# Whole-row accumulation of group 1 in its own PSUM banks, with the layer-0 products moved into the psS and psX banks

A Trainium2 kernel in raw Bass, reviewed for correctness before it was run.

## The reference

~~~python
import numpy as np
import jax
import jax.numpy as jnp
def _softmax(x, axis=-1):
    return jax.nn.softmax(x, axis=axis)
def _gelu(x):
    return jax.nn.gelu(x, approximate=True)
def _silu(x):
    return jax.nn.silu(x)
def _sigmoid(x):
    return jax.nn.sigmoid(x)
def _layernorm(x, axis=-1, eps=1e-05):
    m = jnp.mean(x, axis=axis, keepdims=True)
    v = jnp.var(x, axis=axis, keepdims=True)
    return (x - m) / jnp.sqrt(v + eps)
def _scatter_add(tgt, idx, src, axis=0):
    return tgt.at[idx].add(src)
def _segment_sum(src, seg, n):
    return jax.ops.segment_sum(src, seg, n)
kernel_name = 'mk_adj_resnorm_d2_adj_r2_5184ae'
def setup_inputs(seed: int=0):
    np.random.seed(seed)
    _w = jnp.asarray
    def _rec_inputs():
        import jax
        import jax.numpy as jnp
        _gk = jax.random.key(seed)
        x = -0.0002928 + 1 * jax.random.normal(jax.random.fold_in(_gk, 1), (4096, 256), jnp.float32)
        _a = jax.random.bernoulli(jax.random.fold_in(_gk, 2), 0.000976562, (4096, 4096))
        adj = _a.astype(jnp.int32)
        return (x, adj)
    x, adj = _rec_inputs()
    def _L0_gnn_setup():
        import jax, jax.numpy as jnp
        import numpy as np
        N = 4096
        D_IN = 256
        D_OUT = 256
        key = jax.random.key(seed)
        k1, k2, k3, k4 = jax.random.split(key, 4)
        node_feats = jax.random.normal(k1, (N, D_IN), dtype=jnp.float32)
        adj_matrix = jax.random.randint(k2, (N, N), 0, 2, dtype=jnp.int32)
        w_self = jax.random.normal(k3, (D_OUT, D_IN), dtype=jnp.float32) * D_IN ** (-0.5)
        w_neigh = jax.random.normal(k4, (D_OUT, D_IN), dtype=jnp.float32) * D_IN ** (-0.5)
        return {'node_feats': node_feats, 'adj_matrix': adj_matrix, 'w_self': w_self, 'w_neigh': w_neigh}
    _L0_gnn_all = _L0_gnn_setup()
    _L0_gnn_in = {k: v for k, v in _L0_gnn_all.items() if k in ('w_self', 'w_neigh')}
    del _L0_gnn_all
    def _L1_gnn_setup():
        import jax, jax.numpy as jnp
        import numpy as np
        N, D_IN, D_OUT = (4096, 256, 256)
        key = jax.random.key(seed)
        ks = jax.random.split(key, 8)
        scale_in = 1.0 / np.sqrt(D_IN)
        scale_cat = 1.0 / np.sqrt(2 * D_OUT)
        return {'x': jax.random.normal(ks[0], (N, D_IN), dtype=jnp.float32), 'adj': jax.random.randint(ks[1], (N, N), 0, 2, dtype=jnp.int32), 'W_self': jax.random.uniform(ks[2], (D_IN, D_OUT), jnp.float32, -scale_in, scale_in), 'b_self': jax.random.uniform(ks[3], (D_OUT,), jnp.float32, -scale_in, scale_in), 'W_nb': jax.random.uniform(ks[4], (D_IN, D_OUT), jnp.float32, -scale_in, scale_in), 'b_nb': jax.random.uniform(ks[5], (D_OUT,), jnp.float32, -scale_in, scale_in), 'W_comb': jax.random.uniform(ks[6], (2 * D_OUT, D_OUT), jnp.float32, -scale_cat, scale_cat), 'b_comb': jax.random.uniform(ks[7], (D_OUT,), jnp.float32, -scale_cat, scale_cat)}
    _L1_gnn_all = _L1_gnn_setup()
    _L1_gnn_in = {k: v for k, v in _L1_gnn_all.items() if k in ('W_self', 'b_self', 'W_nb', 'b_nb', 'W_comb', 'b_comb')}
    del _L1_gnn_all
    return {'x': x, 'adj': adj, 'L0_gnn_w_self': _L0_gnn_in['w_self'], 'L0_gnn_w_neigh': _L0_gnn_in['w_neigh'], 'L1_gnn_W_self': _L1_gnn_in['W_self'], 'L1_gnn_b_self': _L1_gnn_in['b_self'], 'L1_gnn_W_nb': _L1_gnn_in['W_nb'], 'L1_gnn_b_nb': _L1_gnn_in['b_nb'], 'L1_gnn_W_comb': _L1_gnn_in['W_comb'], 'L1_gnn_b_comb': _L1_gnn_in['b_comb']}
def reference(x, adj, L0_gnn_w_self, L0_gnn_w_neigh, L1_gnn_W_self, L1_gnn_b_self, L1_gnn_W_nb, L1_gnn_b_nb, L1_gnn_W_comb, L1_gnn_b_comb):
    import jax
    import jax.numpy as jnp
    def _L0_gnn_ref(node_feats, adj_matrix, w_self, w_neigh):
        import jax, jax.numpy as jnp
        import numpy as np
        N = 4096
        D_IN = 256
        D_OUT = 256
        adj_f = adj_matrix.astype(node_feats.dtype)
        s = adj_f @ node_feats[:, 0]
        has_neigh = jnp.sum(adj_matrix, axis=1) > 0
        s = jnp.where(has_neigh, s, jnp.zeros_like(s))
        neigh_term = s[:, None] * jnp.sum(w_neigh, axis=1)[None, :]
        return jax.nn.relu(node_feats @ w_self.T + neigh_term)
    def _L1_gnn_ref(x, adj, W_self, b_self, W_nb, b_nb, W_comb, b_comb):
        import jax, jax.numpy as jnp
        import numpy as np
        N, D_IN, D_OUT = (4096, 256, 256)
        mask = (adj > 0).astype(x.dtype)
        deg = jnp.sum(mask, axis=1, keepdims=True)
        agg = mask @ x / jnp.maximum(deg, 1.0)
        self_f = x @ W_self + b_self
        nb_f = agg @ W_nb + b_nb
        combined = jnp.concatenate([self_f, nb_f], axis=-1)
        out = combined @ W_comb + b_comb
        return jax.nn.relu(out)
    x = _layernorm(x + _L0_gnn_ref(x, adj, L0_gnn_w_self, L0_gnn_w_neigh), axis=-1)
    x = _layernorm(x + _L1_gnn_ref(x, adj, L1_gnn_W_self, L1_gnn_b_self, L1_gnn_W_nb, L1_gnn_b_nb, L1_gnn_W_comb, L1_gnn_b_comb), axis=-1)
    return x
_drawn_inputs = setup_inputs
def setup_inputs(seed=0):
    import zlib
    import numpy as np
    out = dict(_drawn_inputs(seed))
    spreads = {}
    factors = {'L1_gnn_b_self': 6.279, 'L1_gnn_b_nb': 5.302, 'L1_gnn_b_comb': 3.203}
    for name, (base, spread) in spreads.items():
        noise = np.random.default_rng([zlib.crc32(name.encode()), seed]).standard_normal(out[name].shape)
        drawn = base * np.exp(spread * noise) if base else spread * noise
        out[name] = jnp.asarray(drawn.astype(out[name].dtype))
    for name, factor in factors.items():
        out[name] = (out[name] * factor).astype(out[name].dtype)
    return out
~~~

## The kernel before

This version passed the check below.

~~~python
from contextlib import ExitStack
import concourse.bass as bass
from concourse import mybir
from concourse.alu_op_type import AluOpType as ALU
ACT = mybir.ActivationFunctionType
F32 = mybir.dt.float32
F16 = mybir.dt.float16
BF16 = mybir.dt.bfloat16
FP8 = mybir.dt.float8e4
I32 = mybir.dt.int32
U8 = mybir.dt.uint8
P = 128
N = 4096
D = 256
DH = D // P
IW = 512
GROUPS = N // IW
TPG = IW // P
JT = N // P
CT = 2
CHUNKS = JT // CT
SLOTS = 4
AHEAD = CHUNKS // 2
SCALE = 2.0 ** 11
EPS = 1e-5
ONE_FP8 = 56.0
SREP = 32
BN = 6
def build(nc, adjT, xtile, xT, xcol, w0T, wnT, wsT, wbT, wc, bcol, bcomb, ident_d, comb_d, sel_d, out):
    with ExitStack() as ctx:
        def sb(name, shape, dt):
            return ctx.enter_context(nc.sbuf_tensor(name, shape, dt))
        def sem(name):
            return ctx.enter_context(nc.semaphore(name))
        mask = sb("mask", [P, GROUPS * JT * IW], U8)
        mask8 = mask[:, :].bitcast(FP8)
        part32 = mask[:, :].bitcast(F32)
        ROW32 = JT * IW // 4
        x1hl = sb("x1hl", [P, JT * 2 * D], F16)
        ARENA = 8192
        arena = sb("arena", [P, ARENA], F32)
        SLOTW = CT * IW
        stage = [arena[:, k * SLOTW:(k + 1) * SLOTW].bitcast(I32) for k in range(SLOTS)]
        GD = TPG * D
        x0 = arena[:, SLOTS * SLOTW:SLOTS * SLOTW + GD]
        x0T = arena[:, SLOTS * SLOTW + GD:SLOTS * SLOTW + 2 * GD]
        x1s = arena[:, SLOTS * SLOTW + 2 * GD:SLOTS * SLOTW + 3 * GD]
        aggT = [arena[:, k * DH * IW:(k + 1) * DH * IW] for k in range(2)]
        x1f = [arena[:, 2 * GD + k * GD:3 * GD + k * GD] for k in range(2)]
        z = [arena[:, 4 * GD + k * GD:5 * GD + k * GD] for k in range(2)]
        x1T = arena[:, 6 * GD:7 * GD]
        selfb = [arena[:, 7 * GD + k * D:7 * GD + (k + 1) * D] for k in range(2)]
        w0 = sb("w0", [P, DH * D], F32)
        wself = sb("wself", [P, DH * D], F32)
        wnb = sb("wnb", [P, DH * D], F32)
        wnsum = sb("wnsum", [P, D], F32)
        bias3 = sb("bias3", [3, D], BF16)
        ones3 = sb("ones3", [3, P], BF16)
        ident = sb("ident", [P, P], F32)
        comb = sb("comb", [P, 2], F32)
        xs = sb("xs", [P, JT * SREP], BF16)
        xc = sb("xc", [P, JT], F32)
        srow = sb("srow", [P, IW], F32)
        sdeg = sb("sdeg", [P, 2 * TPG], F32)
        scol = sb("scol", [P, TPG], F32)
        dmax = sb("dmax", [P, TPG], F32)
        rdeg = sb("rdeg", [P, JT], F32)
        stats = sb("stats", [P, TPG * BN], F32)
        mv = sb("mv", [P, TPG * 2], F32)
        ve = sb("ve", [P, TPG], F32)
        sd = sb("sd", [P, TPG], F32)
        r0 = sb("r0", [P, TPG], F32)
        rt = sb("rt", [P, TPG], F32)
        rstd = sb("rstd", [P, TPG], F32)
        raw = x1hl[:, 12 * 2 * D:].bitcast(F32)
        wn_r = raw[:, 0:DH * D]
        ws_r = raw[:, DH * D:2 * DH * D]
        wb_r = raw[:, 2 * DH * D:3 * DH * D]
        wc_r = raw[:, 3 * DH * D:5 * DH * D]
        bc_r = raw[:, 5 * DH * D:5 * DH * D + 12]
        ones_r = raw[:, 5 * DH * D + 12:5 * DH * D + 12 + P]
        bcomb_r = raw[0:3, 6 * DH * D:6 * DH * D + D]
        bsum = raw[0:3, 6 * DH * D + D:6 * DH * D + 2 * D]
        brem = raw[0:3, 7 * DH * D:7 * DH * D + D]
        bacc = raw[0:3, 7 * DH * D + D:7 * DH * D + 2 * D]
        sel = raw[0:3, 8 * DH * D:8 * DH * D + 3]
        bpart = x1hl[0:3, 10 * 2 * D:10 * 2 * D + D].bitcast(BF16)
        xrem = raw[:, 9 * DH * D:9 * DH * D + JT]
        def ps(name, banks):
            return ctx.enter_context(nc.psum_tensor(name, [P, banks * 512], F32))
        acc0 = ps("acc0", 2)
        work = ps("work", 2)
        fin = ps("fin", 2)
        psS = ps("psS", 1)
        psX = ps("psX", 1)
        names = """bias_steps bsum_ready xc_in wn_in ident_in const_in b_in raw_in adj0 adj1 adj2 adj3 x0_in x0T_in ones_set xs_ready
            wprod_ready wprod_taken bias_ready mask_ready l0_ready s_ready srow_ready comb_ready
            comb_taken scol_ready guard_in rdeg_ready pre_ready u_ready st_ready mv_ready ve_ready sd_ready
            r_steps rstd_ready x1s_ready hi_ready lo_ready sum_ready part_ready acc0_ready
            x1f_ready xt_ready x1T_ready agg_ready sum2_ready fin_ready selfb_ready v_ready z_ready st2_ready
            mv2_ready ve2_ready sd2_ready r2_steps rstd2_ready out_ready out_done0 out_done1 prep dmax_ready""".split()
        S = {n: sem(n) for n in names}
        adj_in = [S["adj%d" % k] for k in range(SLOTS)]
        out_done = [S["out_done%d" % k] for k in range(2)]
        block = ctx.enter_context(nc.Block())
        @block.sync
        def _(sp):
            def load(chunk, slot):
                sp.dma_start(stage[slot], adjT[bass.ds(chunk, 1), :, :].rearrange("c p n -> p (c n)")
                             ).then_inc(adj_in[slot], 16)
            for s in range(SLOTS):
                load(s, s)
            with sp.Fori(1, GROUPS * CHUNKS // SLOTS) as m:
                for s in range(SLOTS):
                    sp.wait_ge(S["mask_ready"], m * SLOTS + (s + 1 - SLOTS))
                    load(m * SLOTS + s, s)
            for n, g in enumerate(FINAL_ORDER):
                sp.wait_ge(S["out_ready"], TPG * (n + 1))
                sp.dma_start(out[g], z[n % 2]).then_inc(out_done[n % 2], 16)
            for b in range(2):
                sp.wait_ge(out_done[b], 16 * (GROUPS // 2))
        @block.gpsimd
        def _(pool):
            steps = [0]
            def step(ins):
                steps[0] += 1
                ins.then_inc(S["bias_steps"], 1)
                pool.wait_ge(S["bias_steps"], steps[0])
            pool.wait_ge(S["b_in"], 32)
            pool.wait_ge(S["bsum_ready"], 1)
            step(nc.gpsimd.tensor_tensor(brem, bsum, bcomb_r, ALU.add))
            step(nc.gpsimd.tensor_scalar(brem, brem, SCALE, None, ALU.mult))
            step(nc.gpsimd.tensor_copy(bpart, brem))
            step(nc.gpsimd.tensor_scalar(bacc, bpart, sel[:, 0:1], None, ALU.mult))
            for m in range(1, 3):
                step(nc.gpsimd.tensor_tensor(brem, brem, bpart, ALU.subtract))
                step(nc.gpsimd.tensor_copy(bpart, brem))
                step(nc.gpsimd.tensor_scalar(bsum, bpart, sel[:, m:m + 1], None, ALU.mult))
                step(nc.gpsimd.tensor_tensor(bacc, bacc, bsum, ALU.add))
            nc.gpsimd.tensor_copy(bias3[:, :], bacc).then_inc(S["bias_ready"], 1)
            for n, g in enumerate(FINAL_ORDER):
                if n == 0:
                    pool.wait_ge(S["lo_ready"], JT)
                if n >= 2:
                    pool.wait_ge(S["z_ready"], TPG * (n - 1))
                    pool.wait_ge(S["xt_ready"], 2 * (n - 1))
                for k in range(TPG):
                    o = (g * TPG + k) * 2 * D
                    nc.gpsimd.tensor_tensor(x1f[n % 2][:, k * D:(k + 1) * D], x1hl[:, o:o + D],
                                            x1hl[:, o + D:o + 2 * D], ALU.add).then_inc(S["x1f_ready"], 1)
        @block.scalar
        def _(act):
            act.dma_start(xc[:, :], xcol).then_inc(S["xc_in"], 16)
            act.dma_start(w0[:, :], w0T).then_inc(S["const_in"], 16)
            act.dma_start(x0T, xT[0]).then_inc(S["x0T_in"], 16)
            act.dma_start(wn_r, wnT).then_inc(S["wn_in"], 16)
            act.dma_start(comb[:, :], comb_d).then_inc(S["const_in"], 16)
            act.dma_start(x0, xtile[0]).then_inc(S["x0_in"], 16)
            act.wait_ge(S["wprod_ready"], 1)
            nc.scalar.copy(wnsum[:, :], acc0[:, 0:D]).then_inc(S["wprod_taken"], 1)
            def weights():
                act.wait_ge(S["mask_ready"], CHUNKS - SLOTS)
                act.dma_start(ws_r, wsT).then_inc(S["raw_in"], 16)
                act.dma_start(wb_r, wbT).then_inc(S["raw_in"], 16)
                act.dma_start(wc_r, wc).then_inc(S["raw_in"], 16)
                act.dma_start(bc_r, bcol).then_inc(S["raw_in"], 16)
                act.dma_start(bcomb_r, bcomb).then_inc(S["b_in"], 16)
                act.dma_start(sel, sel_d).then_inc(S["b_in"], 16)
                act.dma_start(ident[:, :], ident_d).then_inc(S["ident_in"], 16)
            def folded():
                act.wait_ge(S["wprod_ready"], 2)
                nc.scalar.copy(wself[:, :], work[:, 0:DH * D]).then_inc(S["wprod_taken"], 1)
                act.wait_ge(S["wprod_ready"], 3)
                nc.scalar.copy(wnb[:, :], work[:, 512:512 + DH * D]).then_inc(S["wprod_taken"], 1)
                act.wait_ge(S["wprod_ready"], 4)
                nc.scalar.copy(bsum, psX[0:3, 0:D]).then_inc(S["bsum_ready"], 1)
            def partial(g):
                act.wait_ge(S["sum_ready"], g)
                nc.scalar.copy(part32[:, bass.ds(g * ROW32, DH * IW)], work[:, :]).then_inc(S["part_ready"], 1)
            def layer0(g):
                act.wait_ge(S["s_ready"], g + 1)
                nc.scalar.copy(srow[:, :], psS[:, :]).then_inc(S["srow_ready"], 1)
                act.wait_ge(S["ve_ready"], g + 1)
                nc.scalar.activation(sd[:, :], ve[:, :], ACT.Sqrt).then_inc(S["sd_ready"], 1)
                for k in range(TPG):
                    act.wait_ge(S["x1s_ready"], g * TPG + k + 1)
                    nc.scalar.copy(x1hl[:, bass.ds((g * TPG + k) * 2 * D, D)],
                                   x1s[:, k * D:(k + 1) * D]).then_inc(S["hi_ready"], 1)
            def next_xT(g):
                act.wait_ge(S["l0_ready"], g + 1)
                act.dma_start(x0T, xT[bass.ds(g + 1, 1)].rearrange("c p n -> p (c n)")
                              ).then_inc(S["x0T_in"], 16)
            def next_x(g):
                act.wait_ge(S["x1s_ready"], TPG * g + TPG)
                act.dma_start(x0, xtile[bass.ds(g + 1, 1)].rearrange("c p n -> p (c n)")
                              ).then_inc(S["x0_in"], 16)
            weights()
            next_xT(0)
            layer0(0)
            next_x(0)
            folded()
            next_xT(1)
            layer0(1)
            next_x(1)
            act.wait_ge(S["bias_ready"], 1)
            with act.Fori(2, GROUPS - 1) as g:
                partial(g - 1)
                next_xT(g)
                layer0(g)
                next_x(g)
            partial(GROUPS - 2)
            layer0(GROUPS - 1)
            def transposed(n):
                for h in range(2):
                    act.wait_ge(S["xt_ready"], 2 * n + h + 1)
                    if n >= 1 and h == 0:
                        act.wait_ge(S["fin_ready"], TPG * n)
                    if n == 0 and h == 0:
                        act.wait_ge(S["lo_ready"], JT)
                    bank = psS if h == 0 else psX
                    nc.scalar.copy(x1T[:, h * 512:(h + 1) * 512], bank[:, :]).then_inc(S["x1T_ready"], 1)
            def self_parts(n):
                for k in range(TPG):
                    t = n * TPG + k
                    act.wait_ge(S["fin_ready"], t + 1)
                    if t >= 2:
                        act.wait_ge(S["v_ready"], t - 1)
                    nc.scalar.copy(selfb[t % 2], fin[:, (t % 2) * 512 + D:(t % 2) * 512 + 2 * D]
                                   ).then_inc(S["selfb_ready"], 1)
                act.wait_ge(S["ve2_ready"], n + 1)
                nc.scalar.activation(sd[:, :], ve[:, :], ACT.Sqrt).then_inc(S["sd2_ready"], 1)
            for n in range(GROUPS):
                transposed(n)
                self_parts(n)
        @block.vector
        def _(dve):
            nc.vector.memset(xs[:, :], 0.0).then_inc(S["prep"], 1)
            nc.vector.memset(ones3[:, :], 1.0).then_inc(S["ones_set"], 1)
            nc.vector.memset(ones_r, 1.0).then_inc(S["ones_set"], 1)
            xsv = xs[:, :].rearrange("p (j c) -> p c j", c=SREP)
            dve.wait_ge(S["xc_in"], 16)
            dve.wait_ge(S["prep"], 1)
            nc.vector.tensor_copy(xsv[:, 0, :], xc[:, :]).then_inc(S["prep"], 1)
            dve.wait_ge(S["prep"], 2)
            nc.vector.tensor_tensor(xc[:, :], xc[:, :], xsv[:, 0, :], ALU.subtract).then_inc(S["prep"], 1)
            dve.wait_ge(S["prep"], 3)
            nc.vector.tensor_copy(xsv[:, 1, :], xc[:, :]).then_inc(S["prep"], 1)
            dve.wait_ge(S["prep"], 4)
            nc.vector.tensor_tensor(xc[:, :], xc[:, :], xsv[:, 1, :], ALU.subtract).then_inc(S["prep"], 1)
            dve.wait_ge(S["prep"], 5)
            nc.vector.tensor_copy(xsv[:, 2, :], xc[:, :]).then_inc(S["xs_ready"], 1)
            nc.vector.memset(xsv[:, 3, :], 1.0).then_inc(S["xs_ready"], 1)
            def to_mask(g, c):
                slot = c % SLOTS
                dve.wait_ge(adj_in[slot], g * (16 * CHUNKS // SLOTS) + 16 * (c // SLOTS + 1))
                nc.vector.tensor_scalar(mask[:, bass.ds(g * (JT * IW) + c * CT * IW, CT * IW)], stage[slot],
                                        0.0, ONE_FP8, ALU.is_gt, ALU.mult).then_inc(S["mask_ready"], 1)
            def degrees(g):
                dve.wait_ge(S["comb_ready"], g + 1)
                nc.vector.tensor_copy(sdeg[:, :], psX[:, 0:2 * TPG]).then_inc(S["comb_taken"], 1)
                dve.wait_ge(S["comb_taken"], g + 1)
                sv = sdeg[:, :].rearrange("p (k c) -> p c k", c=2)
                nc.vector.scalar_tensor_tensor(out=scol[:, :], in0=sv[:, 1, :], scalar=0.0, in1=sv[:, 0, :],
                                               op0=ALU.is_gt, op1=ALU.mult).then_inc(S["scol_ready"], 1)
                nc.vector.tensor_scalar(dmax[:, :], sv[:, 1, :], 1.0, None, ALU.max).then_inc(S["dmax_ready"], 1)
            def pre_act(g, k):
                if k == 0:
                    dve.wait_ge(S["l0_ready"], g + 1)
                    dve.wait_ge(S["scol_ready"], g + 1)
                nc.vector.scalar_tensor_tensor(out=x1s[:, k * D:(k + 1) * D], in0=wnsum[:, :],
                                               scalar=scol[:, k:k + 1], in1=fin[:, k * D:(k + 1) * D],
                                               op0=ALU.mult, op1=ALU.add).then_inc(S["pre_ready"], 1)
            def residual(g, k):
                if k == 0:
                    dve.wait_ge(S["x0_in"], g * 16 + 16)
                dve.wait_ge(S["pre_ready"], g * TPG + k + 1)
                nc.vector.scalar_tensor_tensor(out=x0[:, k * D:(k + 1) * D], in0=x1s[:, k * D:(k + 1) * D],
                                               scalar=0.0, in1=x0[:, k * D:(k + 1) * D],
                                               op0=ALU.max, op1=ALU.add).then_inc(S["u_ready"], 1)
            def halves(src, k, value, count, done):
                dve.wait_ge(value, count)
                nc.vector.bn_stats(stats[:, k * BN:(k + 1) * BN], src).then_inc(done, 1)
            def moments(last):
                for k in range(TPG):
                    nc.vector.bn_aggr(mv[:, 2 * k:2 * k + 2], stats[:, k * BN:(k + 1) * BN]).then_inc(last, 1)
            var = mv[:, :].rearrange("p (k c) -> p c k", c=2)[:, 1, :]
            def epsilon(g, eps, mv_s, ve_s):
                dve.wait_ge(mv_s, g * TPG + TPG)
                nc.vector.tensor_scalar(ve[:, :], var, eps, None, ALU.add).then_inc(ve_s, 1)
            def inv_std(g, gain, sd_s, steps, done):
                dve.wait_ge(sd_s, g + 1)
                nc.vector.reciprocal(r0[:, :], sd[:, :]).then_inc(steps, 1)
                dve.wait_ge(steps, g * 4 + 1)
                nc.vector.tensor_tensor(rt[:, :], r0[:, :], r0[:, :], ALU.mult).then_inc(steps, 1)
                dve.wait_ge(steps, g * 4 + 2)
                nc.vector.tensor_tensor(rt[:, :], rt[:, :], ve[:, :], ALU.mult).then_inc(steps, 1)
                dve.wait_ge(steps, g * 4 + 3)
                nc.vector.tensor_scalar(rt[:, :], rt[:, :], -0.5, 1.5, ALU.mult, ALU.add).then_inc(steps, 1)
                dve.wait_ge(steps, g * 4 + 4)
                nc.vector.scalar_tensor_tensor(out=rstd[:, :], in0=r0[:, :], scalar=gain, in1=rt[:, :],
                                               op0=ALU.mult, op1=ALU.mult).then_inc(done, 1)
            def high_low(g, k):
                dve.wait_ge(S["hi_ready"], g * TPG + k + 1)
                o = (g * TPG + k) * 2 * D
                nc.vector.tensor_tensor(x1hl[:, bass.ds(o + D, D)], x1s[:, k * D:(k + 1) * D],
                                        x1hl[:, bass.ds(o, D)], ALU.subtract).then_inc(S["lo_ready"], 1)
            def normalise(k):
                nc.vector.tensor_scalar(x1s[:, k * D:(k + 1) * D], x0[:, k * D:(k + 1) * D],
                                        mv[:, 2 * k:2 * k + 1], rstd[:, k:k + 1], ALU.subtract, ALU.mult
                                        ).then_inc(S["x1s_ready"], 1)
            def group(g, following):
                for c in range(AHEAD, CHUNKS):
                    to_mask(g, c)
                degrees(g)
                for k in range(TPG):
                    pre_act(g, k)
                    if following is not None and k % 2 == 1:
                        to_mask(following, k // 2)
                for k in range(TPG):
                    residual(g, k)
                for k in range(TPG):
                    halves(x0[:, k * D:(k + 1) * D], k, S["u_ready"], g * TPG + k + 1, S["st_ready"])
                    if following is not None and k % 2 == 1:
                        to_mask(following, 2 + k // 2)
                dve.wait_ge(S["dmax_ready"], g + 1)
                dve.wait_ge(S["st_ready"], g * TPG + TPG)
                nc.vector.reciprocal(rdeg[:, bass.ds(g * TPG, TPG)], dmax[:, :]).then_inc(S["rdeg_ready"], 1)
                moments(S["mv_ready"])
                epsilon(g, EPS, S["mv_ready"], S["ve_ready"])
                if following is not None:
                    to_mask(following, 4)
                inv_std(g, SCALE, S["sd_ready"], S["r_steps"], S["rstd_ready"])
                dve.wait_ge(S["rstd_ready"], g + 1)
                for k in range(TPG):
                    normalise(k)
                if following is not None:
                    to_mask(following, 5)
                for k in range(TPG):
                    high_low(g, k)
                if following is not None:
                    to_mask(following, 6)
                    to_mask(following, 7)
            for c in range(AHEAD):
                to_mask(0, c)
            dve.wait_ge(S["wprod_taken"], 1)
            with dve.Fori(0, GROUPS - 1) as g:
                group(g, g + 1)
            group(GROUPS - 1, None)
            def gather(n, g):
                if n >= 2:
                    dve.wait_ge(S["fin_ready"], TPG * (n - 1))
                if g == GROUPS - 1:
                    dve.wait_ge(S["sum_ready"], g)
                    dve.wait_ge(S["lo_ready"], JT)
                    nc.vector.tensor_copy(aggT[n % 2], work[:, :]).then_inc(S["agg_ready"], 1)
                elif g == 0:
                    dve.wait_ge(S["acc0_ready"], 1)
                    nc.vector.tensor_copy(aggT[n % 2], acc0[:, :]).then_inc(S["agg_ready"], 1)
                else:
                    dve.wait_ge(S["sum2_ready"], g)
                    dve.wait_ge(S["part_ready"], g)
                    bank = work if g % 2 else acc0
                    nc.vector.tensor_tensor(aggT[n % 2], bank[:, :], part32[:, g * ROW32:g * ROW32 + DH * IW],
                                            ALU.add).then_inc(S["agg_ready"], 1)
            def layer1(n, g):
                zn = z[n % 2]
                if n >= 2:
                    dve.wait_ge(out_done[n % 2], 16 * (n // 2))
                for k in range(TPG):
                    t = n * TPG + k
                    dve.wait_ge(S["selfb_ready"], t + 1)
                    if t == 0:
                        dve.wait_ge(S["rdeg_ready"], GROUPS)
                    nc.vector.scalar_tensor_tensor(
                        out=zn[:, k * D:(k + 1) * D], in0=fin[:, (t % 2) * 512:(t % 2) * 512 + D],
                        scalar=rdeg[:, g * TPG + k:g * TPG + k + 1], in1=selfb[t % 2],
                        op0=ALU.mult, op1=ALU.add).then_inc(S["v_ready"], 1)
                    dve.wait_ge(S["v_ready"], t + 1)
                    dve.wait_ge(S["x1f_ready"], t + 1)
                    nc.vector.scalar_tensor_tensor(
                        out=zn[:, k * D:(k + 1) * D], in0=zn[:, k * D:(k + 1) * D], scalar=0.0,
                        in1=x1f[n % 2][:, k * D:(k + 1) * D], op0=ALU.max, op1=ALU.add
                    ).then_inc(S["z_ready"], 1)
                for k in range(TPG):
                    halves(zn[:, k * D:(k + 1) * D], k, S["z_ready"], n * TPG + k + 1, S["st2_ready"])
                dve.wait_ge(S["st2_ready"], n * TPG + TPG)
                moments(S["mv2_ready"])
            def layer1_norm(n):
                zn = z[n % 2]
                epsilon(n, EPS * SCALE * SCALE, S["mv2_ready"], S["ve2_ready"])
                inv_std(n, 1.0, S["sd2_ready"], S["r2_steps"], S["rstd2_ready"])
                dve.wait_ge(S["rstd2_ready"], n + 1)
                for k in range(TPG):
                    nc.vector.tensor_scalar(zn[:, k * D:(k + 1) * D], zn[:, k * D:(k + 1) * D],
                                            mv[:, 2 * k:2 * k + 1], rstd[:, k:k + 1], ALU.subtract, ALU.mult
                                            ).then_inc(S["out_ready"], 1)
            gather(0, FINAL_ORDER[0])
            gather(1, FINAL_ORDER[1])
            for n, g in enumerate(FINAL_ORDER):
                layer1(n, g)
                layer1_norm(n)
                if n + 2 < GROUPS:
                    gather(n + 2, FINAL_ORDER[n + 2])
        @block.tensor
        def _(pe):
            mm = nc.tensor.matmul
            def fold(dst, lhs, rhs0):
                for h in range(DH):
                    for m in range(DH):
                        last = mm(dst[:, h * D:(h + 1) * D], lhs[:, m * D + h * P:m * D + (h + 1) * P],
                                  wc_r[:, (rhs0 + m) * D:(rhs0 + m + 1) * D], start=(m == 0), stop=(m == DH - 1))
                last.then_inc(S["wprod_ready"], 1)
            pe.wait_ge(S["ones_set"], 2)
            pe.wait_ge(S["wn_in"], 16)
            for m in range(DH):
                last = mm(acc0[:, 0:D], ones_r, wn_r[:, m * D:(m + 1) * D], start=(m == 0), stop=(m == DH - 1))
            last.then_inc(S["wprod_ready"], 1)
            def folds():
                pe.wait_ge(S["raw_in"], 64)
                fold(work[:, 0:512], ws_r, 0)
                fold(work[:, 512:1024], wb_r, DH)
                pe.wait_ge(S["comb_taken"], 1)
                for m in range(2 * DH):
                    last = mm(psX[0:3, 0:D], bc_r[:, 3 * m:3 * m + 3], wc_r[:, m * D:(m + 1) * D],
                              start=(m == 0), stop=(m == 2 * DH - 1))
                last.then_inc(S["wprod_ready"], 1)
            def layer0_products(g):
                pe.wait_ge(S["x0T_in"], 16 * (g + 1))
                if g == 0:
                    pe.wait_ge(S["const_in"], 32)
                else:
                    pe.wait_ge(S["pre_ready"], TPG * g)
                for k in range(TPG):
                    for h in range(DH):
                        last = mm(fin[:, k * D:(k + 1) * D], x0T[:, h * IW + k * P:h * IW + (k + 1) * P],
                                  w0[:, h * D:(h + 1) * D], start=(h == 0), stop=(h == DH - 1))
                last.then_inc(S["l0_ready"], 1)
            def neighbour_sums(g, first, end):
                if g == 0 and first == 0:
                    pe.wait_ge(S["xs_ready"], 2)
                elif first == 0:
                    pe.wait_ge(S["srow_ready"], g)
                for j in range(first, end):
                    if j % CT == 0:
                        pe.wait_ge(S["mask_ready"], g * CHUNKS + j // CT + 1)
                    q = j % 4 * SREP
                    last = mm(psS[q:q + SREP, :], xs[:, j * SREP:(j + 1) * SREP],
                              mask8[:, (g * JT + j) * IW:(g * JT + j + 1) * IW],
                              start=(j < 4), stop=(j >= JT - 4), tile_position=(0, q))
                if end == JT:
                    last.then_inc(S["s_ready"], 1)
            def columns(g):
                pe.wait_ge(S["srow_ready"], g + 1)
                if g == 1:
                    pe.wait_ge(S["bsum_ready"], 1)
                elif g >= 2:
                    pe.wait_ge(S["comb_taken"], g)
                for k in range(TPG):
                    last = mm(psX[:, 2 * k:2 * k + 2], srow[:, k * P:(k + 1) * P], comb[:, :],
                              start=True, stop=True)
                last.then_inc(S["comb_ready"], 1)
            def aggregate(dst, g, j, start, stop):
                for part in range(2):
                    for h in range(DH):
                        o = (j * 2 + part) * D + h * P
                        last = mm(dst[:, h * IW:(h + 1) * IW], x1hl[:, o:o + P],
                                  mask8[:, (g * JT + j) * IW:(g * JT + j + 1) * IW],
                                  start=(start and part == 0), stop=(stop and part == 1))
                return last
            layer0_products(0)
            neighbour_sums(0, 0, AHEAD * CT)
            for g in range(GROUPS):
                neighbour_sums(g, AHEAD * CT, JT)
                if g == 0:
                    columns(0)
                if g == 1:
                    pe.wait_ge(S["wprod_taken"], 3)
                elif g >= 2:
                    pe.wait_ge(S["part_ready"], g - 1)
                for j in range(TPG * g):
                    if j == TPG // 2:
                        columns(g)
                    aggregate(work, g, j, j == 0, False)
                if g == 0:
                    folds()
                if g + 1 < GROUPS:
                    layer0_products(g + 1)
                    neighbour_sums(g + 1, 0, AHEAD * CT)
                if g >= 1:
                    for k in range(TPG):
                        pe.wait_ge(S["lo_ready"], TPG * g + k + 1)
                        last = aggregate(work, g, TPG * g + k, False, k == TPG - 1)
                    last.then_inc(S["sum_ready"], 1)
                else:
                    pe.wait_ge(S["wprod_taken"], 1)
                for k in range(TPG):
                    pe.wait_ge(S["lo_ready"], TPG * g + k + 1)
                    j = TPG * g + k
                    last = aggregate(acc0, 0, j, j == 0, j == JT - 1)
            last.then_inc(S["acc0_ready"], 1)
            def turn_x1(n):
                for h in range(2):
                    bank = psS if h == 0 else psX
                    if n >= 1:
                        pe.wait_ge(S["x1T_ready"], 2 * (n - 1) + h + 1)
                    elif h == 1:
                        pe.wait_ge(S["comb_taken"], GROUPS)
                    pe.wait_ge(S["x1f_ready"], TPG * n + 2 * h + 2)
                    for q in range(4):
                        k, f = 2 * h + q // 2, q % 2
                        last = nc.tensor.transpose(bank[:, q * P:(q + 1) * P],
                                                   x1f[n % 2][:, k * D + f * P:k * D + (f + 1) * P], ident[:, :])
                    last.then_inc(S["xt_ready"], 1)
            def layer1_products(n):
                pe.wait_ge(S["agg_ready"], n + 1)
                if n == 0:
                    pe.wait_ge(S["bias_ready"], 1)
                for k in range(TPG):
                    t = n * TPG + k
                    b = (t % 2) * 512
                    if t >= 2:
                        pe.wait_ge(S["v_ready"], t - 1)
                    else:
                        pe.wait_ge(S["pre_ready"], TPG * GROUPS)
                    for h in range(DH):
                        mm(fin[:, b:b + D], aggT[n % 2][:, h * IW + k * P:h * IW + (k + 1) * P],
                           wnb[:, h * D:(h + 1) * D], start=(h == 0), stop=(h == DH - 1))
                    mm(fin[:, b + D:b + 2 * D], ones3[:, :], bias3[:, :], start=True, stop=False)
                    if k % 2 == 0:
                        pe.wait_ge(S["x1T_ready"], 2 * n + k // 2 + 1)
                    for h in range(DH):
                        last = mm(fin[:, b + D:b + 2 * D], x1T[:, (2 * k + h) * P:(2 * k + h + 1) * P],
                                  wself[:, h * D:(h + 1) * D], start=False, stop=(h == DH - 1))
                    last.then_inc(S["fin_ready"], 1)
            pe.wait_ge(S["ident_in"], 16)
            turn_x1(0)
            layer1_products(0)
            for g in range(1, GROUPS - 1):
                turn_x1(g)
                pe.wait_ge(S["agg_ready"], g)
                for j in range(TPG * (g + 1), JT):
                    last = aggregate(work if g % 2 else acc0, g, j, j == TPG * (g + 1), j == JT - 1)
                last.then_inc(S["sum2_ready"], 1)
                layer1_products(g)
            turn_x1(GROUPS - 1)
            layer1_products(GROUPS - 1)
FINAL_ORDER = [GROUPS - 1] + list(range(GROUPS - 1))
def kernel(**inputs):
    import numpy as _np
    import concourse.bacc as _bacc
    from concourse import mybir as _mybir
    from concourse.bass_utils import run_bass_kernel_spmd as _run
    a = {k: _np.asarray(v) for k, v in inputs.items()}
    x = a["x"]
    rows = lambda w, t: w.reshape(t, P, -1).transpose(1, 0, 2).reshape(P, -1)
    bias = _np.concatenate([a["L1_gnn_b_self"], a["L1_gnn_b_nb"]]).reshape(2 * DH, P)
    comb = _np.zeros((P, 2), _np.float32)
    for q in range(4):
        comb[q * SREP:q * SREP + 3, 0] = 1.0
        comb[q * SREP + 3, 1] = 1.0
    arrays = {
        "adjT": a["adj"].reshape(GROUPS, IW, CHUNKS, CT, P).transpose(0, 2, 4, 3, 1)
                        .reshape(GROUPS * CHUNKS, P, CT * IW),
        "xtile": x.reshape(GROUPS, TPG, P, D).transpose(0, 2, 1, 3).reshape(GROUPS, P, TPG * D),
        "xT": x.T.reshape(DH, P, GROUPS, IW).transpose(2, 1, 0, 3).reshape(GROUPS, P, DH * IW),
        "xcol": x[:, 0].reshape(JT, P).T,
        "w0T": rows(a["L0_gnn_w_self"].T, DH),
        "wnT": rows(a["L0_gnn_w_neigh"].T, DH),
        "wsT": rows(a["L1_gnn_W_self"].T, DH),
        "wbT": rows(a["L1_gnn_W_nb"].T, DH),
        "wc": rows(a["L1_gnn_W_comb"], 2 * DH),
        "bcol": _np.repeat(bias.T, 3, axis=1),
        "bcomb": _np.broadcast_to(a["L1_gnn_b_comb"], (3, D)),
        "ident": _np.eye(P, dtype=_np.float32),
        "comb": comb,
        "sel": _np.eye(3, dtype=_np.float32),
    }
    arrays = {k + "_dram": _np.ascontiguousarray(v) for k, v in arrays.items()}
    nc = _bacc.Bacc("TRN2", target_bir_lowering=False, num_devices=1)
    args = [nc.dram_tensor(k, v.shape, _mybir.dt.from_np(v.dtype), kind="ExternalInput").ap()
            for k, v in arrays.items()]
    out = nc.dram_tensor("out_dram", (GROUPS, P, TPG * D), F32, kind="ExternalOutput").ap()
    build(nc, *args, out)
    r = _run(nc, [arrays], core_ids=[0]).results[0]["out_dram"]
    return r.reshape(GROUPS, P, TPG, D).transpose(0, 2, 1, 3).reshape(N, D)
~~~

## The change

The change frees the two `fin` banks during the first phase by putting the layer-0 products into `psS` and `psX`, which are idle once the neighbour sums and degree columns have been read. The freed banks become `acc1`, which accumulates the aggregate of group 1 over all source tiles as they appear, as `acc0` already does for group 0. Group 1 then needs no partial sum and no second pass: ScalarE copies the finished sum into the dead mask space, and layer 1 reads it there as its stationary operand. The mask conversions on VectorE are also spread differently between the layer-0 steps.

~~~diff
--- before.py
+++ after.py
@@ -88,18 +88,19 @@
         xrem = raw[:, 9 * DH * D:9 * DH * D + JT]
         def ps(name, banks):
             return ctx.enter_context(nc.psum_tensor(name, [P, banks * 512], F32))
         acc0 = ps("acc0", 2)
+        acc1 = ps("acc1", 2)
         work = ps("work", 2)
-        fin = ps("fin", 2)
         psS = ps("psS", 1)
         psX = ps("psX", 1)
+        fin = acc1
         names = """bias_steps bsum_ready xc_in wn_in ident_in const_in b_in raw_in adj0 adj1 adj2 adj3 x0_in x0T_in ones_set xs_ready
             wprod_ready wprod_taken bias_ready mask_ready l0_ready s_ready srow_ready comb_ready
             comb_taken scol_ready guard_in rdeg_ready pre_ready u_ready st_ready mv_ready ve_ready sd_ready
             r_steps rstd_ready x1s_ready hi_ready lo_ready sum_ready part_ready acc0_ready
             x1f_ready xt_ready x1T_ready agg_ready sum2_ready fin_ready selfb_ready v_ready z_ready st2_ready
-            mv2_ready ve2_ready sd2_ready r2_steps rstd2_ready out_ready out_done0 out_done1 prep dmax_ready""".split()
+            mv2_ready ve2_ready sd2_ready r2_steps rstd2_ready out_ready acc1_ready whole1_ready out_done0 out_done1 prep dmax_ready""".split()
         S = {n: sem(n) for n in names}
         adj_in = [S["adj%d" % k] for k in range(SLOTS)]
         out_done = [S["out_done%d" % k] for k in range(2)]
         block = ctx.enter_context(nc.Block())
@@ -174,43 +175,44 @@
                 nc.scalar.copy(wnb[:, :], work[:, 512:512 + DH * D]).then_inc(S["wprod_taken"], 1)
                 act.wait_ge(S["wprod_ready"], 4)
                 nc.scalar.copy(bsum, psX[0:3, 0:D]).then_inc(S["bsum_ready"], 1)
             def partial(g):
-                act.wait_ge(S["sum_ready"], g)
+                act.wait_ge(S["sum_ready"], g - 1)
                 nc.scalar.copy(part32[:, bass.ds(g * ROW32, DH * IW)], work[:, :]).then_inc(S["part_ready"], 1)
-            def layer0(g):
+            def layer0(g, last=False):
                 act.wait_ge(S["s_ready"], g + 1)
                 nc.scalar.copy(srow[:, :], psS[:, :]).then_inc(S["srow_ready"], 1)
+                if not last:
+                    act.wait_ge(S["l0_ready"], 2 * g + 2)
+                    act.dma_start(x0T, xT[bass.ds(g + 1, 1)].rearrange("c p n -> p (c n)")
+                                  ).then_inc(S["x0T_in"], 16)
                 act.wait_ge(S["ve_ready"], g + 1)
                 nc.scalar.activation(sd[:, :], ve[:, :], ACT.Sqrt).then_inc(S["sd_ready"], 1)
                 for k in range(TPG):
                     act.wait_ge(S["x1s_ready"], g * TPG + k + 1)
                     nc.scalar.copy(x1hl[:, bass.ds((g * TPG + k) * 2 * D, D)],
                                    x1s[:, k * D:(k + 1) * D]).then_inc(S["hi_ready"], 1)
-            def next_xT(g):
-                act.wait_ge(S["l0_ready"], g + 1)
-                act.dma_start(x0T, xT[bass.ds(g + 1, 1)].rearrange("c p n -> p (c n)")
-                              ).then_inc(S["x0T_in"], 16)
             def next_x(g):
                 act.wait_ge(S["x1s_ready"], TPG * g + TPG)
                 act.dma_start(x0, xtile[bass.ds(g + 1, 1)].rearrange("c p n -> p (c n)")
                               ).then_inc(S["x0_in"], 16)
             weights()
-            next_xT(0)
             layer0(0)
             next_x(0)
             folded()
-            next_xT(1)
             layer0(1)
             next_x(1)
             act.wait_ge(S["bias_ready"], 1)
-            with act.Fori(2, GROUPS - 1) as g:
+            layer0(2)
+            next_x(2)
+            with act.Fori(3, GROUPS - 1) as g:
                 partial(g - 1)
-                next_xT(g)
                 layer0(g)
                 next_x(g)
             partial(GROUPS - 2)
-            layer0(GROUPS - 1)
+            layer0(GROUPS - 1, last=True)
+            act.wait_ge(S["acc1_ready"], 1)
+            nc.scalar.copy(part32[:, ROW32:ROW32 + DH * IW], acc1[:, :]).then_inc(S["whole1_ready"], 1)
             def transposed(n):
                 for h in range(2):
                     act.wait_ge(S["xt_ready"], 2 * n + h + 1)
                     if n >= 1 and h == 0:
@@ -264,12 +266,15 @@
                                                op0=ALU.is_gt, op1=ALU.mult).then_inc(S["scol_ready"], 1)
                 nc.vector.tensor_scalar(dmax[:, :], sv[:, 1, :], 1.0, None, ALU.max).then_inc(S["dmax_ready"], 1)
             def pre_act(g, k):
                 if k == 0:
-                    dve.wait_ge(S["l0_ready"], g + 1)
                     dve.wait_ge(S["scol_ready"], g + 1)
+                if k % 2 == 0:
+                    dve.wait_ge(S["l0_ready"], 2 * g + k // 2 + 1)
+                bank = psS if k < 2 else psX
                 nc.vector.scalar_tensor_tensor(out=x1s[:, k * D:(k + 1) * D], in0=wnsum[:, :],
-                                               scalar=scol[:, k:k + 1], in1=fin[:, k * D:(k + 1) * D],
+                                               scalar=scol[:, k:k + 1],
+                                               in1=bank[:, k % 2 * D:(k % 2 + 1) * D],
                                                op0=ALU.mult, op1=ALU.add).then_inc(S["pre_ready"], 1)
             def residual(g, k):
                 if k == 0:
                     dve.wait_ge(S["x0_in"], g * 16 + 16)
@@ -311,18 +316,22 @@
             def group(g, following):
                 for c in range(AHEAD, CHUNKS):
                     to_mask(g, c)
                 degrees(g)
+                if following is not None:
+                    to_mask(following, 0)
                 for k in range(TPG):
                     pre_act(g, k)
-                    if following is not None and k % 2 == 1:
-                        to_mask(following, k // 2)
+                    if following is not None and k == 2:
+                        to_mask(following, 1)
                 for k in range(TPG):
                     residual(g, k)
+                    if following is not None and k == 1:
+                        to_mask(following, 2)
                 for k in range(TPG):
                     halves(x0[:, k * D:(k + 1) * D], k, S["u_ready"], g * TPG + k + 1, S["st_ready"])
-                    if following is not None and k % 2 == 1:
-                        to_mask(following, 2 + k // 2)
+                    if following is not None and k == 1:
+                        to_mask(following, 3)
                 dve.wait_ge(S["dmax_ready"], g + 1)
                 dve.wait_ge(S["st_ready"], g * TPG + TPG)
                 nc.vector.reciprocal(rdeg[:, bass.ds(g * TPG, TPG)], dmax[:, :]).then_inc(S["rdeg_ready"], 1)
                 moments(S["mv_ready"])
@@ -332,14 +341,15 @@
                 inv_std(g, SCALE, S["sd_ready"], S["r_steps"], S["rstd_ready"])
                 dve.wait_ge(S["rstd_ready"], g + 1)
                 for k in range(TPG):
                     normalise(k)
+                    if following is not None and k == 1:
+                        to_mask(following, 5)
                 if following is not None:
-                    to_mask(following, 5)
+                    to_mask(following, 6)
                 for k in range(TPG):
                     high_low(g, k)
                 if following is not None:
-                    to_mask(following, 6)
                     to_mask(following, 7)
             for c in range(AHEAD):
                 to_mask(0, c)
             dve.wait_ge(S["wprod_taken"], 1)
@@ -349,18 +359,18 @@
             def gather(n, g):
                 if n >= 2:
                     dve.wait_ge(S["fin_ready"], TPG * (n - 1))
                 if g == GROUPS - 1:
-                    dve.wait_ge(S["sum_ready"], g)
+                    dve.wait_ge(S["sum_ready"], g - 1)
                     dve.wait_ge(S["lo_ready"], JT)
                     nc.vector.tensor_copy(aggT[n % 2], work[:, :]).then_inc(S["agg_ready"], 1)
                 elif g == 0:
                     dve.wait_ge(S["acc0_ready"], 1)
                     nc.vector.tensor_copy(aggT[n % 2], acc0[:, :]).then_inc(S["agg_ready"], 1)
-                else:
-                    dve.wait_ge(S["sum2_ready"], g)
-                    dve.wait_ge(S["part_ready"], g)
-                    bank = work if g % 2 else acc0
+                elif g >= 2:
+                    dve.wait_ge(S["sum2_ready"], g - 1)
+                    dve.wait_ge(S["part_ready"], g - 1)
+                    bank = acc0 if g % 2 else work
                     nc.vector.tensor_tensor(aggT[n % 2], bank[:, :], part32[:, g * ROW32:g * ROW32 + DH * IW],
                                             ALU.add).then_inc(S["agg_ready"], 1)
             def layer1(n, g):
                 zn = z[n % 2]
@@ -398,9 +408,9 @@
             gather(1, FINAL_ORDER[1])
             for n, g in enumerate(FINAL_ORDER):
                 layer1(n, g)
                 layer1_norm(n)
-                if n + 2 < GROUPS:
+                if 3 <= n + 2 < GROUPS:
                     gather(n + 2, FINAL_ORDER[n + 2])
         @block.tensor
         def _(pe):
             mm = nc.tensor.matmul
@@ -418,29 +428,31 @@
             def folds():
                 pe.wait_ge(S["raw_in"], 64)
                 fold(work[:, 0:512], ws_r, 0)
                 fold(work[:, 512:1024], wb_r, DH)
-                pe.wait_ge(S["comb_taken"], 1)
+                pe.wait_ge(S["pre_ready"], TPG)
                 for m in range(2 * DH):
                     last = mm(psX[0:3, 0:D], bc_r[:, 3 * m:3 * m + 3], wc_r[:, m * D:(m + 1) * D],
                               start=(m == 0), stop=(m == 2 * DH - 1))
                 last.then_inc(S["wprod_ready"], 1)
             def layer0_products(g):
                 pe.wait_ge(S["x0T_in"], 16 * (g + 1))
                 if g == 0:
                     pe.wait_ge(S["const_in"], 32)
-                else:
-                    pe.wait_ge(S["pre_ready"], TPG * g)
-                for k in range(TPG):
+                for k in range(TPG):
+                    if k == 2:
+                        pe.wait_ge(S["comb_taken"], g + 1)
+                    bank = psS if k < 2 else psX
                     for h in range(DH):
-                        last = mm(fin[:, k * D:(k + 1) * D], x0T[:, h * IW + k * P:h * IW + (k + 1) * P],
+                        last = mm(bank[:, k % 2 * D:(k % 2 + 1) * D], x0T[:, h * IW + k * P:h * IW + (k + 1) * P],
                                   w0[:, h * D:(h + 1) * D], start=(h == 0), stop=(h == DH - 1))
-                last.then_inc(S["l0_ready"], 1)
+                    if k % 2 == 1:
+                        last.then_inc(S["l0_ready"], 1)
             def neighbour_sums(g, first, end):
                 if g == 0 and first == 0:
                     pe.wait_ge(S["xs_ready"], 2)
                 elif first == 0:
-                    pe.wait_ge(S["srow_ready"], g)
+                    pe.wait_ge(S["pre_ready"], TPG * g - 2)
                 for j in range(first, end):
                     if j % CT == 0:
                         pe.wait_ge(S["mask_ready"], g * CHUNKS + j // CT + 1)
                     q = j % 4 * SREP
@@ -452,10 +464,10 @@
             def columns(g):
                 pe.wait_ge(S["srow_ready"], g + 1)
                 if g == 1:
                     pe.wait_ge(S["bsum_ready"], 1)
-                elif g >= 2:
-                    pe.wait_ge(S["comb_taken"], g)
+                if g >= 1:
+                    pe.wait_ge(S["pre_ready"], TPG * g)
                 for k in range(TPG):
                     last = mm(psX[:, 2 * k:2 * k + 2], srow[:, k * P:(k + 1) * P], comb[:, :],
                               start=True, stop=True)
                 last.then_inc(S["comb_ready"], 1)
@@ -466,65 +478,66 @@
                         last = mm(dst[:, h * IW:(h + 1) * IW], x1hl[:, o:o + P],
                                   mask8[:, (g * JT + j) * IW:(g * JT + j + 1) * IW],
                                   start=(start and part == 0), stop=(stop and part == 1))
                 return last
-            layer0_products(0)
             neighbour_sums(0, 0, AHEAD * CT)
             for g in range(GROUPS):
                 neighbour_sums(g, AHEAD * CT, JT)
-                if g == 0:
-                    columns(0)
-                if g == 1:
-                    pe.wait_ge(S["wprod_taken"], 3)
-                elif g >= 2:
-                    pe.wait_ge(S["part_ready"], g - 1)
-                for j in range(TPG * g):
-                    if j == TPG // 2:
-                        columns(g)
-                    aggregate(work, g, j, j == 0, False)
+                columns(g)
+                layer0_products(g)
                 if g == 0:
                     folds()
+                if g == 2:
+                    pe.wait_ge(S["wprod_taken"], 3)
+                elif g >= 3:
+                    pe.wait_ge(S["part_ready"], g - 2)
+                dst = acc1 if g == 1 else work
+                for j in range(TPG * g):
+                    aggregate(dst, g, j, j == 0, False)
                 if g + 1 < GROUPS:
-                    layer0_products(g + 1)
                     neighbour_sums(g + 1, 0, AHEAD * CT)
-                if g >= 1:
-                    for k in range(TPG):
-                        pe.wait_ge(S["lo_ready"], TPG * g + k + 1)
-                        last = aggregate(work, g, TPG * g + k, False, k == TPG - 1)
+                if g == 0:
+                    pe.wait_ge(S["wprod_taken"], 1)
+                for k in range(TPG):
+                    pe.wait_ge(S["lo_ready"], TPG * g + k + 1)
+                    last = aggregate(dst if g else acc0, g, TPG * g + k, g == 0 and k == 0, g > 1 and k == TPG - 1)
+                if g >= 2:
                     last.then_inc(S["sum_ready"], 1)
-                else:
-                    pe.wait_ge(S["wprod_taken"], 1)
-                for k in range(TPG):
-                    pe.wait_ge(S["lo_ready"], TPG * g + k + 1)
-                    j = TPG * g + k
-                    last = aggregate(acc0, 0, j, j == 0, j == JT - 1)
-            last.then_inc(S["acc0_ready"], 1)
+                for h in (1, 0):
+                    if g > h:
+                        for k in range(TPG):
+                            j = TPG * g + k
+                            last = aggregate((acc0, acc1)[h], h, j, False, j == JT - 1)
+                        if g == GROUPS - 1:
+                            last.then_inc(S["acc0_ready" if h == 0 else "acc1_ready"], 1)
             def turn_x1(n):
                 for h in range(2):
                     bank = psS if h == 0 else psX
                     if n >= 1:
                         pe.wait_ge(S["x1T_ready"], 2 * (n - 1) + h + 1)
                     elif h == 1:
-                        pe.wait_ge(S["comb_taken"], GROUPS)
+                        pe.wait_ge(S["pre_ready"], TPG * GROUPS)
                     pe.wait_ge(S["x1f_ready"], TPG * n + 2 * h + 2)
                     for q in range(4):
                         k, f = 2 * h + q // 2, q % 2
                         last = nc.tensor.transpose(bank[:, q * P:(q + 1) * P],
                                                    x1f[n % 2][:, k * D + f * P:k * D + (f + 1) * P], ident[:, :])
                     last.then_inc(S["xt_ready"], 1)
             def layer1_products(n):
-                pe.wait_ge(S["agg_ready"], n + 1)
+                if n != 2:
+                    pe.wait_ge(S["agg_ready"], n + 1 if n < 2 else n)
                 if n == 0:
                     pe.wait_ge(S["bias_ready"], 1)
                 for k in range(TPG):
                     t = n * TPG + k
                     b = (t % 2) * 512
                     if t >= 2:
                         pe.wait_ge(S["v_ready"], t - 1)
                     else:
-                        pe.wait_ge(S["pre_ready"], TPG * GROUPS)
+                        pe.wait_ge(S["whole1_ready"], 1)
+                    agg = part32[:, ROW32:ROW32 + DH * IW] if n == 2 else aggT[n % 2]
                     for h in range(DH):
-                        mm(fin[:, b:b + D], aggT[n % 2][:, h * IW + k * P:h * IW + (k + 1) * P],
+                        mm(fin[:, b:b + D], agg[:, h * IW + k * P:h * IW + (k + 1) * P],
                            wnb[:, h * D:(h + 1) * D], start=(h == 0), stop=(h == DH - 1))
                     mm(fin[:, b + D:b + 2 * D], ones3[:, :], bias3[:, :], start=True, stop=False)
                     if k % 2 == 0:
                         pe.wait_ge(S["x1T_ready"], 2 * n + k // 2 + 1)
@@ -534,17 +547,17 @@
                     last.then_inc(S["fin_ready"], 1)
             pe.wait_ge(S["ident_in"], 16)
             turn_x1(0)
             layer1_products(0)
-            for g in range(1, GROUPS - 1):
-                turn_x1(g)
-                pe.wait_ge(S["agg_ready"], g)
-                for j in range(TPG * (g + 1), JT):
-                    last = aggregate(work if g % 2 else acc0, g, j, j == TPG * (g + 1), j == JT - 1)
-                last.then_inc(S["sum2_ready"], 1)
-                layer1_products(g)
-            turn_x1(GROUPS - 1)
-            layer1_products(GROUPS - 1)
+            for n in range(1, GROUPS):
+                turn_x1(n)
+                g = n + 1
+                if g < GROUPS - 1:
+                    pe.wait_ge(S["agg_ready"], n)
+                    for j in range(TPG * (g + 1), JT):
+                        last = aggregate(acc0 if g % 2 else work, g, j, j == TPG * (g + 1), j == JT - 1)
+                    last.then_inc(S["sum2_ready"], 1)
+                layer1_products(n)
 FINAL_ORDER = [GROUPS - 1] + list(range(GROUPS - 1))
 def kernel(**inputs):
     import numpy as _np
     import concourse.bacc as _bacc
~~~

## The check

The check is the build for the chip, then a run in the instruction-level simulator with its race detector on. The run must end, and the outputs must be finite and agree with the reference within bounds. The ways it can end:

A. it passes
B. a data race: two accesses to the same memory (SBUF, PSUM or DRAM) that nothing orders, a PSUM bank conflict among them
C. a semaphore race: a wait that different increments can meet, or an increment or clear that is not ordered with a wait and can change what the wait sees
D. deadlock or hang: instructions wait on each other for ever, whether the build finds the cycle, the simulator stops, or the run times out
E. NaN or inf turns up in an output or on the way
F. wrong values: finite, but they differ from the reference by more than the check allows
G. a read of memory that was never written or still holds another tile's data, or an access out of bounds
H. the build refuses the kernel: no space, an operand or instruction that the hardware rules do not allow, or a check of the builder such as low-precision accumulation
I. the chip stops the program with an error

## The review, before the run

**PSUM budget.** `acc0`, `acc1` and `work` take two banks each and `psS` and `psX` one each, which makes eight. `fin = acc1` is an alias, so its hand-over needs ordering.

**psS, per group.**
- The neighbour sums end with `s_ready`, and ScalarE copies to `srow`.
- `columns(g)` waits `srow_ready, g + 1` before `layer0_products(g)` overwrites the bank.
- `pre_act` k=0,1 waits `l0_ready` 2g+1.
- The next `neighbour_sums` waits `pre_ready, TPG * g - 2`, which is exactly `pre_act(g-1, 1)`.

**psX, per group.**
- `columns(g)` waits `pre_ready` 4g.
- `degrees` reads the bank and raises `comb_taken`.
- Products k=2,3 wait `comb_taken, g + 1`, and `pre_act` k=2 waits `l0_ready` 2g+2.
- `folds` waits `pre_ready, TPG`, and `columns(1)` waits `bsum_ready`.
- `turn_x1(0)` waits `pre_ready` 32 for psX. For psS, `x1f_ready` follows `lo_ready` 32, which PE has itself waited for.

**l0_ready.** It now rises twice a group. ScalarE waits 2g+2 before reloading `x0T`, so all readers are done. Loads are one initial plus g=0..6, giving 128, and the last wait is 16·8.

**sum_ready and part_ready.**
- `sum_ready` rises for g=2..7, six times. `partial(g)` waits g-1 and `gather(0, 7)` waits 6.
- `partial` runs for 2..5 in the loop and then 6, five times. PE at g≥3 waits `part_ready, g - 2`, which is the copy of group g-1. At g=7 that is 5.
- `work` is first reused after `folds` at g=2, behind `wprod_taken` 3.

**acc1 to fin.** The group opens at g=1, j=0. Each later trip adds four tiles, and it stops at j=31 with `acc1_ready`. ScalarE copies it and raises `whole1_ready`. Layer-1 products t=0 and t=1, one per bank, both wait for that. From t=2 the old `v_ready` rule holds.

**Mask space as storage.** `part32` for group 1 covers mask tiles j=0..7 of that group. `acc1_ready` comes after every matmul that reads them, and group 1 has no second pass. For g=2..6 the second pass starts at j≥12, clear of the overwritten eight tiles.

**Layer-1 renumbering.** This deserves the least trust.
- `gather` is called for n=0, 1, 3..7, so `agg_ready` reaches 1, 2, 3..7. PE waits n+1 for n<2, nothing for n=2, and n above that. These agree.
- The second pass for g=n+1 waits `agg_ready, n`. At n=1 `work` is free after `gather(0)`. At n=2 `acc0` is free after `gather(1)`. At n=3 `work` is free after `gather(3, 2)`, whose count is 3. At n=4 and n=5 the previous user of the bank is again the one counted.
- Bank parity agrees on both sides: odd g in `acc0`, even g in `work`. `sum2_ready` g-1 matches passes g=2..6.
- `aggT` reuse: `gather(3)` waits `fin_ready` 8, which is the end of products(1).

**Deadlock.** ScalarE now waits for `l0_ready` between `srow` and the square root. PE reaches those products needing only `srow`, the earlier `x0T` load and `comb_taken`, none of which lies behind that wait. `partial(g-1)` needs the end of PE's trip g-1, which needs ScalarE's work only up to `layer0(g-1)`, and masks and `lo_ready` that VectorE makes without PE's later work.

**Masks.** The chunks of `following` still run 0..7 in order, once each, so `mask_ready` counts and slot reuse are unchanged.

**Weights held in x1hl.** `bias_ready` is waited for before `layer0(2)`, and `bpart` lies in tile 10. Raw weights start at tile 12, and ScalarE has already seen `wprod_ready` 4.

**Numerics and flags.** The first matmul of each accumulation carries `start`. Two products sharing a bank run one after the other, so the second clear, which per the Trainium skill (PSUM — Partial Sum Buffer) clears bits and not data, harms nothing. Operand dtypes and alignment match earlier uses.

Chances: A 0.90, B 0.03, C 0.01, D 0.02, E 0.005, F 0.02, G 0.005, H 0.01, I 0.0.

Forecast: A

## The result

The version failed with a data race.

~~~text
RaceCondition: Single-core race (core 0)
READ(comb) without proper synchronization with prior op WRITE(comb) that updates const_in to 32, but this READ only waited on const_in >= 16. The prior op is SDMA packets on HWDGE queue of Activation (qActDynamicHW) engines 0,1,2,3,4,5,6,7,8,9,10,11,12,13,14,15 (#4 on engine 0).
Prior Instruction I-199 : ACT DMACopy out=[dt.float32@comb_set:[[2, 128], [1, 2]]] in=[dt.float32@comb_dram_set:[[2, 128], [1, 2]]] queue=qActDynamicHW mode=Copy oob_is_err=True cce_op=AluOpType.bypass single_packet=False ant_dge_precooked=True  update:S[const_in]+=16
Current Instruction I-1348 :  PE Matmult wait:S[srow_ready]>=1 out=[dt.float32@psX_set:[[512, 128], [1, 2]]] in=[dt.float32@comb_set:[[2, 128], [1, 2]], dt.float32@srow_set:[[512, 128], [1, 128]]] start_tensor_calc=True stop_tensor_calc=True tile_size=(128, 128) tile_position=(0, 0) 
~~~

## The repair

A later version passed the same check. Against the failing version:

~~~diff
--- before.py
+++ after.py
@@ -436,8 +436,6 @@
                 last.then_inc(S["wprod_ready"], 1)
             def layer0_products(g):
                 pe.wait_ge(S["x0T_in"], 16 * (g + 1))
-                if g == 0:
-                    pe.wait_ge(S["const_in"], 32)
                 for k in range(TPG):
                     if k == 2:
                         pe.wait_ge(S["comb_taken"], g + 1)
@@ -463,6 +461,8 @@
                     last.then_inc(S["s_ready"], 1)
             def columns(g):
                 pe.wait_ge(S["srow_ready"], g + 1)
+                if g == 0:
+                    pe.wait_ge(S["const_in"], 32)
                 if g == 1:
                     pe.wait_ge(S["bsum_ready"], 1)
                 if g >= 1:
~~~

## Which parts matter

Each of these was run through the same check:

- only the part of the repair at lines 439 to 440 (from `if g == 0:`) of the failing version: failed with a data race, as before
- only the part of the repair at lines 466 to 466 (from `if g == 1:`) of the failing version: passed the check

## Why

**The lines.** `comb` is loaded once, by ScalarE: `act.dma_start(comb[:, :], comb_d).then_inc(S["const_in"], 16)`. The load of `w0` raises the same semaphore by 16, so only `const_in` at 32 says that both have landed.

The tensor engine has one wait on `const_in`, in `layer0_products`: `if g == 0:` / `pe.wait_ge(S["const_in"], 32)`. It covers two reads. One is of `w0`, in that function. The other is of `comb`, in `columns`: `last = mm(psX[:, 2 * k:2 * k + 2], srow[:, k * P:(k + 1) * P], comb[:, :],`. `columns` has no wait of its own for `comb`.

**What the change did.** Before it, PE called `layer0_products(0)` ahead of `neighbour_sums(0, 0, AHEAD * CT)`, so the wait for 32 came before every call of `columns`. The change deletes that early call. The loop now runs `columns(g)` and then `layer0_products(g)`. At g=0, `columns(0)` therefore reads `comb` before PE reaches the wait.

**The order at g=0.** PE's waits before `columns(0)` are on `ones_set`, `wn_in`, `xs_ready` and `mask_ready`. Inside it comes `srow_ready, g + 1`, which is 1. At g=0 the `if g == 1:` and `if g >= 1:` waits are skipped, so the four matmuls follow.

`srow_ready` comes from ScalarE, which issued the load of `comb` earlier. Issuing a DMA is not its completion, and ScalarE never waits on `const_in`. Nothing on this path says that `comb` has landed.

**The message.** The reader is `PE Matmult wait:S[srow_ready]>=1`. After the change `srow_ready` is waited for only in `columns`, and a value of 1 means g=0. The output `psX_set:[[512, 128], [1, 2]]` and the operand `comb_set` fit that matmul. The tool wants `const_in` at 32.

It credits PE with 16 although PE has executed no wait on `const_in`. A likely source is `wn_in`: on ScalarE's queue the load of `wn_r` comes after that of `w0` and before that of `comb`. The tool's rule is not printed, so this is not settled.

**The repair.** It moves the two lines into `columns`, after the wait on `srow_ready`. The runs of parts decide which half matters.
- The addition in `columns` alone passed the check. It orders both loads before the first read of `comb`.
- The removal from `layer0_products` alone failed with a data race, as before. It is only tidying: `columns(0)` precedes `layer0_products(0)` on PE, so `w0` is covered by the moved wait.

This is a cure and does not merely silence the check. PE now waits for the total that the two loads give together. A wait for 16 would not do, because both loads feed one semaphore. Later groups need no wait, since `comb` and `w0` are never written again.

The aliasing of `fin` to `acc1`, the renumbered counts and the moved mask chunks have nothing to do with this race. The repaired version keeps them and passes.

## On a chip

The missing order is real. The Trainium skill (DMA: Bandwidth & Descriptors) gives the completion semaphore as the ordering an author has, so a late load could let PE multiply by stale `comb` and spoil group 0's neighbour sums and degrees without an error. By the code the load is issued early and `columns(0)` comes only after all of group 0's mask chunks, so the data would probably have arrived in practice; no chip run is shown.

## The review in hindsight

The review gave A 0.90 and B 0.03, and missed the fault. The gap is in its treatment of `columns`: "`columns(g)` waits `srow_ready, g + 1` before `layer0_products(g)` overwrites the bank", and then "`columns(g)` waits `pre_ready` 4g." Both statements hold, and both follow the banks that are written or reused. The other operand of the matmul, `comb`, was never traced to its load.

It said nothing of whether the loads of `comb` and `w0` were still waited for in the new order. The deadlock paragraph shows the same gap: it says PE reaches the products "needing only `srow`, the earlier `x0T` load and `comb_taken`", which leaves out the `const_in` wait in `layer0_products(0)`.

The code shows it without a run. The diff removes the call `layer0_products(0)` that stood before `neighbour_sums(0, 0, AHEAD * CT)` on PE and places `columns(g)` before `layer0_products(g)`. A search for `const_in` finds two DMAs and one wait, and that wait now stands after the first read of `comb`.

The renumbered layer-1 counts, which the review named as deserving the least trust, are kept unchanged in the version that passes; the fault lay in the calls whose order had changed.

## What to carry to other kernels

When a change reorders calls on an engine, list every wait inside the moved call and ask which later code relied on it without having one of its own. Trace each operand of each instruction to its writer, including constants loaded once, and find the wait that precedes the first read in the new order. A wait for a shared load semaphore belongs before the first read of any buffer it covers, and where loads may be in flight on it together it must ask for the total that they give; a wait on one engine does not by itself order reads on another.
